# A change to a kernel

A Trainium2 kernel in raw Bass. Each change is traced through the code before it is run; then its result is given, and at the end why.

## The inputs

From the reference program:

~~~python
kernel_name = 'mk_decoder_postln_d1_seqx_r4_22f595'
~~~

The reference program's inputs, by name, type and shape:

~~~text
x: float32 [8, 256, 256]
ctx_768: float32 [8, 77, 192]
L0_attn_W_qkv: float32 [256, 768]
L0_attn_W_out: float32 [256, 256]
L0_xattn_Wq: float32 [256, 256]
L0_xattn_bq: float32 [256]
L0_xattn_Wk: float32 [192, 256]
L0_xattn_bk: float32 [256]
L0_xattn_Wv: float32 [192, 256]
L0_xattn_bv: float32 [256]
L0_ffn_expert_sel: float32 [32, 256]
L0_ffn_keys: float32 [32, 256, 128]
L0_ffn_values: float32 [32, 128, 256]
~~~

## The kernel

This version passes the check below. Parts that the changes do not touch are left out, as marked.

~~~python
from contextlib import ExitStack
import concourse.bass as bass
from concourse import mybir
F32 = mybir.dt.float32
BF16 = mybir.dt.bfloat16
I32 = mybir.dt.int32
U32 = mybir.dt.uint32
ALU = mybir.AluOpType
ACT = mybir.ActivationFunctionType
AX = mybir.AxisListType
P = 128
NEG = -1.0e30
MAGIC = 12582912.0
LN_EPS = 1e-5
def decoder_layer(nc, x, ctx_in, w_qkv, w_out, wq, bq, wk, bk, wv, bv, expert_sel, keys, values, out, rows_dram, parts_dram):
    B, S, D = x.shape
    LK, TXT = ctx_in.shape[1:]
    NE, _, ES = keys.shape
    TOPK, HEADS, DH, WIN = 4, 16, 16, 64
    DC = D // P
    TB = S // P
    NT = B * TB
    PAIRS = HEADS // 2
    HC = HEADS // DC
    GP = PAIRS // DC
    NQ = S // WIN
    NG = NQ * DC
# ... lines 28 to 30 left out
    ROW = D + 2
# ... lines 32 to 37 left out
    with ExitStack() as stack:
        def sb(name, shape, dt=F32):
            return stack.enter_context(nc.sbuf_tensor(name, shape, dt))
        def ps(name):
            return stack.enter_context(nc.psum_tensor(name, [P, 512], F32))
        def sem(name):
            return stack.enter_context(nc.semaphore(name))
# ... lines 45 to 53 left out
        row_id = sb("row_id", [P, TB, TOPK], I32)
        eps_col = sb("eps_col", [P, 1])
# ... lines 56 to 58 left out
        wq_sb = sb("wq_sb", [P, DC, D])
        wk_sb = sb("wk_sb", [P, D])
        wk2_sb = sb("wk2_sb", [TXT2, D])
        wv_sb = sb("wv_sb", [P, D])
        wv2_sb = sb("wv2_sb", [TXT2, D])
        bq_sb = sb("bq_sb", [P, DC])
        bk_sb = sb("bk_sb", [P, DC])
        bv_sb = sb("bv_sb", [LK, D])
        sel_rows = sb("sel_rows", [NE, D])
        sel_t = sb("sel_t", [P, DC, NE])
        keys_sb = sb("keys_sb", [P, NE, DC, ES])
# ... lines 70 to 79 left out
        qx = sb("qx", [P, DC * NQ, HC, WIN])
        kt = sb("kt", [P, DC, S])
        vw = sb("vw", [P, 3, PAIRS, VC])
# ... lines 83 to 88 left out
        r1 = sb("r1", [P, TB, D])
        x1 = sb("x1", [P, TB, D])
# ... lines 91 to 102 left out
        p2 = sb("p2", [P, TB, LK])
        p2t = sb("p2t", [LK, TB, P])
        r2 = sb("r2", [P, TB, D])
        xs = sb("xs", [P, TB, TOPK, ROW])
        x2t = sb("x2t", [P, DC, S])
# ... lines 108 to 110 left out
        top_v = sb("top_v", [P, TB, 8])
        top_i = sb("top_i", [P, TB, 8], U32)
        top_f = sb("top_f", [P, TB, TOPK])
        onehot = sb("onehot", [P, TB * TOPK, NE])
        picked = sb("picked", [P, TB, NE], BF16)
        so_far = sb("so_far", [P, NE], BF16)
        place = sb("place", [P, TB, NE])
# ... lines 118 to 123 stand in the diff
        bank_o = ps("bank_o")
        bank_m = [ps(f"bank_m{i}") for i in range(3)]
        JOBS = ["xt", "q", "k", "v", "at", "op", "x2t", "x1t", "lg", "cq", "rk", "cs", "p2t", "co"]
        LATE = {**{j: 0 for j in ("xt", "q", "k", "v")},
                **{j: 1 for j in ("at", "op", "x1t", "cq", "cs", "p2t", "co")},
                **{j: 2 for j in ("x2t", "lg", "rk")}}
        job_bank = {j: bank_m[n % 3] for n, j in enumerate(JOBS)}
        done = {j: sem("pe_" + j) for j in JOBS}
        freed = {j: sem("free_" + j) for j in JOBS}
        wqkv_in = [sem(f"wqkv_in{i}") for i in range(3)]
        ctx_loaded = sem("ctx_loaded")
        weights_in = sem("weights_in")
# ... lines 136 to 143 left out
        slot_step = sem("slot_step")
        ln3_step = sem("ln3_step")
        stats_done = sem("stats_done")
# ... lines 147 to 170 left out
        x2_kept = sem("x2_kept")
# ... lines 172 to 174 left out
        slots_done = sem("slots_done")
        scattered = sem("scattered")
        pads_in = sem("pads_in")
        out_in = sem("out_in")
# ... lines 179 to 190 stand in the diff
        tile_at = sb("tile_at", [P, NE])
        ended = sb("ended", [P, NE])
        its_expert = sb("its_expert", [P, NE])
        tile_row = sb("tile_row", [P, NE])
# ... lines 195 to 197 left out
        row_tab = sb("row_tab", [1, NTILES], I32)
        exp_tab = sb("exp_tab", [1, NTILES], I32)
# ... lines 200 to 209 left out
        h_ready = sem("h_ready")
        y_done = sem("y_done")
        y_copied = sem("y_copied")
        y_sent = [sem(f"y_sent{i}") for i in range(RING)]
# ... lines 214 to 230 stand in the diff
            if not isinstance(n, int) or n > 0:
                eng.wait_ge(s, n)
            if not isinstance(n, int):
                eng.sem_inc(passed[eng_name(eng)], 1)
        def eng_name(eng):
            return str(eng.engine)
        def bank_free(eng, job, b):
# ... lines 238 to 240 left out
            w(eng, freed[last], min(count, B) if isinstance(b, int) else count)
        class Steps:
            def __init__(self, eng, s, per):
                self.eng, self.sem, self.per = eng, s, per
            def begin(self, b):
                self.base, self.n = b * self.per, 0
            def link(self, ins):
                self.n += 1
                ins.then_inc(self.sem, 1)
                self.eng.wait_ge(self.sem, self.base + self.n)
            def end(self):
                assert self.n == self.per, (self.n, self.per)
# ... lines 253 to 262 left out
        def _(sp):
            def x_of(b):
                return x[bass.ds(b, 1)].rearrange("a (t p) d -> p (a t) d", p=P)
            sp.dma_start(xf[:], x_of(0)).then_inc(xf_in, 16)
            for i in range(3):
                sp.dma_start(wqkv_sb[:, :, i * D:i * D + D], w_qkv[:, i * D:i * D + D].rearrange("(c p) n -> p c n", p=P))\
# ... lines 269 to 287 stand in the diff
                for j in range(HC):
                    sp.dma_start(qx[DH * j:DH * j + DH, :, j, :],
                                 qt[DH * j:DH * j + DH, :, :].rearrange("p c (n q) -> p (c n) q", q=WIN)).then_inc(qx_in[j // 2], 16)
# ... lines 291 to 293 left out
            def next_x(b):
                w(sp, done["xt"], b)
                sp.dma_start(xf[:], x_of(b)).then_inc(xf_in, 16)
            def next_residual(b):
                w(sp, freed["op"], b)
# ... lines 299 to 305 stand in the diff
                for c in range(DC):
                    sp.dma_start(keys_sb[:, e, c, :], keys[e, c * P:c * P + P, :].rearrange("e p f -> p e f"))\
                        .then_inc(experts_in, 16)
                sp.dma_start(values_sb[:, e, :], values[e].rearrange("e f v -> f e v")).then_inc(experts_in, 16)
                sp.dma_start(rows_dram.rearrange("(e r) d -> r e d", e=NE)[0:P, e],
                             pad_rows[:].unsqueeze(1).broadcast_to([P, EB, ROW])).then_inc(pads_in, 16)
# ... lines 312 to 321 left out
            with sp.Fori(2, B - 1) as b:
# ... lines 323 to 335 left out
            w(sp, scattered, 16 * TB * TOPK * B)
            def rows_of(i, k):
                w(sp, gx_done, i - RING + 1)
                w(sp, ids_kept, i - RING + 1)
                for j in range(2):
                    r = sp.value_load(row_tab[0:1, bass.ds(i * 2 + j, 1)], min_val=0, max_val=(NE - 1) * SEG + SEG - P)
                    sp.dma_start(xg[k][:, j, :], rows_dram[bass.ds(r, P), :]).then_inc(xg_in[k], 16)
            for k in range(RING):
                rows_of(k, k)
            with sp.Fori(1, NP2 // RING) as m:
# ... lines 346 to 350 left out
            def parts_of(t, k):
                w(sp, half_done, t - PR + 1)
                sp.dma_start(parts_sb[k], parts[bass.ds(t, 1)].rearrange("a p k d -> (a p) k d")).then_inc(parts_in[k], 16)
# ... lines 354 to 359 left out
            for q in range(NT // QT):
                w(sp, out_ready, QT * (q + 1))
                sp.dma_start(out_tiles[:, QT * q:QT * q + QT, :], x2_all[:, QT * q:QT * q + QT, :]).then_inc(out_in, 16)
            w(sp, out_in, 16 * (NT // QT))
        @block.gpsimd
        def _(pool):
            count = [0]
            def link(ins):
                count[0] += 1
                ins.then_inc(chain_p, 1)
                w(pool, chain_p, count[0])
# ... lines 371 to 379 left out
            for h in range(2):
                q = slice(WIN * h, WIN * h + WIN)
# ... lines 382 to 393 left out
            link(pool.memset(eps_col[:], LN_EPS))
            link(pool.iota(e_index[:], pattern=[[0, TB * TOPK], [1, NE]], base=0, channel_multiplier=0,
# ... lines 396 to 398 left out
            link(pool.iota(row_id[:], pattern=[[P * TOPK, TB], [1, TOPK]], base=0, channel_multiplier=TOPK))
# ... lines 400 to 404 left out
            pool.iota(pad_rows[:, D:D + 1].bitcast(I32), pattern=[[0, 1]], base=PAD_ID, channel_multiplier=0)\
                .then_inc(consts, 1)
            def scatter(b):
                w(pool, slots_done, b + 1)
# ... lines 409 to 418 stand in the diff
                    pool.indirect_dma_start(parts_dram, bass.IndirectOffsetOnAxis(ap=id_gate[k][:, j, 0:1].bitcast(U32), axis=0),
                                            yb[k][:, j, :], None, bounds_check=B * S * TOPK - 1,
                                            oob_is_err=False).then_inc(y_sent[k], 16)
            with pool.Fori(0, NP2 // RING) as m:
                for k in range(RING):
# ... lines 424 to 431 stand in the diff
            with pool.Fori(1, NT // PR) as m:
                for k in range(PR):
                    halves(m * PR + k, k, m)
        @block.tensor
# ... lines 436 to 442 stand in the diff
                        pe.transpose(bank_s[1 + h][:, i * LK:i * LK + LK], ctx_sb[:, n, 0:P], ident[0:LK, 0:LK])
                        pe.transpose([bank_t, bank_o][h][0:TXT2, i * LK:i * LK + LK], ctx_sb[:, n, P:TXT], ident[0:LK, 0:LK])
                for c in range(DC):
                    o = bank_s[1][:, HB * LK + c * NE:HB * LK + c * NE + NE]
                    last = pe.transpose(o, sel_rows[:, c * P:c * P + P], ident[0:NE, 0:NE])
                last.then_inc(ctx_turned, 1)
            def make_context(i):
# ... lines 450 to 453 left out
                if i < B // 2:
                    for n in range(2 * i, 2 * i + 2):
                        o = bank[0:LK, n % 2 * D:n % 2 * D + D]
                        pe.matmul(o, ctx_t[:, n * LK:n * LK + LK], wv_sb[:], start=True, stop=False)
                        last = pe.matmul(o, ctx2_t[:, n * LK:n * LK + LK], wv2_sb[:], start=False, stop=True)
                else:
                    c, h = (i - B // 2) // 2, i % 2
                    o = bank[:, 0:HB * LK]
                    f = slice(h * HB * LK, (h + 1) * HB * LK)
                    pe.matmul(o, wk_sb[:, c * P:c * P + P], ctx_t[:, f], start=True, stop=False)
                    last = pe.matmul(o, wk2_sb[:, c * P:c * P + P], ctx2_t[:, f], start=False, stop=True)
                last.then_inc(ctx_made, 1)
            def turn(job, b, src):
                bank_free(pe, job, b)
                for c in range(DC):
                    for t in range(TB):
                        o = job_bank[job][:, c * S + t * P:c * S + t * P + P]
                        last = pe.transpose(o, src(t, c), ident[:])
                last.then_inc(done[job], 1)
            def project(job, b, weights, src):
# ... lines 474 to 478 left out
                last.then_inc(done[job], 1)
            def project_rows(job, b, src, weights):
# ... lines 481 to 485 left out
                last.then_inc(done[job], 1)
            def score(b, g):
                qb, c = g // DC, g % DC
                k0, kw = keys_of(qb)
                n = b * NG + g
# ... lines 491 to 494 left out
                for a in range(GP):
                    if g == 0:
                        pe.wait_ge(qx_in[a], b * 32 + 32)
                    last = pe.matmul(o[:, a * kw:a * kw + kw], qx[:, c * NQ + qb, 2 * a:2 * a + 2, :].rearrange("p h q -> p (h q)"),
                                     kt[:, c, k0:k0 + kw], start=False, stop=True, skip_group_check=True)
                last.then_inc(s_ready, 1)
            def turn_probs(b, g):
                kw = keys_of(g // DC)[1]
                n = b * NG + g
# ... lines 504 to 508 left out
            def attend(b, g):
                qb, c = g // DC, g % DC
                kw = keys_of(qb)[1]
                n = b * NG + g
                window = [0, 0, 2, 1][qb]
                pe.wait_ge(pt_done, n + 1)
                w(pe, norm_done, 2 * n)
                if g == 0:
                    pe.wait_ge(freed["v"], b + 1)
                if g == 2 * DC:
                    pe.wait_ge(vw_in, b * 32 + 32)
                for a in range(GP):
                    last = pe.matmul(bank_o[:, a * VC:a * VC + VC], pt[g % 2][0:kw, a * P:a * P + P],
                                     vw[0:kw, window, c * GP + a, :], start=True, stop=True)
                last.then_inc(pv_done, 1)
            def round_(b, front, tail, late):
                t1, t2 = b - 1, b - 2
                first = isinstance(b, int) and b == 0
                if front:
                    pe.wait_ge(xf_in, b * 16 + 16)
# ... lines 529 to 541 stand in the diff
                    if first:
                        pe.wait_ge(wqkv_in[1], 16)
                    project("k", b, lambda k, c: wqkv_sb[:, k, D + c * P:D + c * P + P], xt)
                if tail:
                    attend(t1, NG - 1)
# ... lines 547 to 550 left out
                if tail:
                    bank_free(pe, "at", b)
                    pe.wait_ge(norm_done, t1 * (2 * NG) + 2 * NG)
                    for qb in range(NQ):
                        last = pe.transpose(job_bank["at"][:, qb * P:qb * P + P], att[:, qb, :], ident[:])
                    last.then_inc(done["at"], 1)
                if first:
                    turn_context()
                    pe.wait_ge(consts, 1)
                if front:
                    pe.wait_ge(freed["k"], b + 1)
# ... lines 562 to 568 stand in the diff
                    project_rows("op", b, att_t, lambda k: wo_sb[:, k, :])
                if front:
                    score(b, 1)
                if first:
# ... lines 573 to 579 stand in the diff
                if first:
                    make_context(2)
                for g in range(3, NG):
                    if front:
                        score(b, g)
                        turn_probs(b, g - 2)
                        attend(b, g - 3)
                    if first:
                        make_context(g)
                    if late and g == 4:
                        pe.wait_ge(freed["x2t"], t2 + 1)
                        bank_free(pe, "lg", b)
                        for t in range(TB):
                            for k in range(DC):
                                last = pe.matmul(job_bank["lg"][:, t * NE:t * NE + NE], x2t[:, k, t * P:t * P + P],
                                                 sel_t[:, k, :], start=(k == 0), stop=(k == DC - 1))
                        last.then_inc(done["lg"], 1)
                    if late and g == 5:
                        bank_free(pe, "rk", b)
                        pe.wait_ge(picked_done, t2 + 1)
# ... lines 600 to 604 left out
                        pe.matmul(o[:, NE:2 * NE], ones_bf[:], so_far[:], start=False, stop=True).then_inc(done["rk"], 1)
                    if not tail:
                        continue
                    if g == 3:
                        pe.wait_ge(x1_done, t1 * TB + TB)
                        turn("x1t", b, lambda t, c: x1[:, t, c * P:c * P + P])
                    if g == 4:
                        pe.wait_ge(freed["x1t"], t1 + 1)
                        project("cq", b, lambda k, c: wq_sb[:, k, c * P:c * P + P], x1t)
                    if g == 5:
                        bank_free(pe, "cs", b)
                        pe.wait_ge(freed["cq"], t1 + 1)
                        for t in range(TB):
                            for k in range(DC):
                                last = pe.matmul(job_bank["cs"][:, t * LK:t * LK + LK], q2t[:, k, t * P:t * P + P],
                                                 k2t[:, k, bass.ds(t1 * LK, LK)], start=(k == 0), stop=(k == DC - 1))
                        last.then_inc(done["cs"], 1)
                    if g == 6:
                        bank_free(pe, "p2t", b)
                        w(pe, freed["cs"], t1 + 1)
                        for t in range(TB):
                            last = pe.transpose(job_bank["p2t"][0:LK, t * P:t * P + P], p2[:, t, :], ident[:])
                        last.then_inc(done["p2t"], 1)
                    if g == 7:
                        bank_free(pe, "co", b)
                        pe.wait_ge(freed["p2t"], t1 + 1)
                        for t in range(TB):
                            last = pe.matmul(job_bank["co"][:, t * D:t * D + D], p2t[:, t, :],
                                             v2[:, bass.ds(t1, 1), :].rearrange("k a d -> k (a d)"), start=True, stop=True)
                        last.then_inc(done["co"], 1)
# ... lines 635 to 640 stand in the diff
                round_(b, True, True, True)
            round_(B, False, True, True)
            round_(B + 1, False, False, True)
            pe.wait_ge(freed["rk"], B)
            pe.wait_ge(slots_done, B)
# ... lines 646 to 652 left out
            def tiles(s, k):
                if not isinstance(s, int) or s < NP2:
# ... lines 655 to 662 left out
                if not isinstance(s, int) or 1 <= s <= NP2:
# ... lines 664 to 673 left out
                if not isinstance(s, int) or 2 <= s <= NP2 + 1:
# ... lines 675 to 677 left out
                    for j in range(2):
                        e = pe.value_load(exp_tab[0:1, bass.ds(i * 2 + j, 1)], min_val=0, max_val=NE - 1)
                        last = pe.matmul(bank_y[u][:, j * D:j * D + D], ht[u][:, j, :],
                                         values_sb[:, bass.ds(e, 1), :], start=True, stop=True)
# ... lines 682 to 690 left out
        def _(act):
# ... lines 692 to 703 left out
            def evict(job, t, dst, src=None):
                act.wait_ge(done[job], t + 1)
                act.activation(dst, job_bank[job][:, 0:DC * S] if src is None else src, ACT.Copy).then_inc(freed[job], 1)
            def rstd(which, t, mv, buf):
                act.wait_ge(var_done[which], t * TB + TB)
                act.activation(buf[:, 1, :], mv[:, :, 1], ACT.Ln, bias=eps_col[:]).then_inc(ln_done[which], 1)
                act.wait_ge(ln_done[which], t + 1)
                act.activation(buf[:, 2, :], buf[:, 1, :], ACT.Exp, scale=-0.5).then_inc(rstd_done[which], 1)
            def round_(b, front, tail, late):
                t1, t2 = b - 1, b - 2
# ... lines 714 to 721 left out
                if late:
                    rstd(1, t2, mv2, lnv2)
                if tail:
                    probs_copy(t1, NG - 1)
# ... lines 726 to 733 left out
                if late:
                    evict("x2t", t2, x2t[:].rearrange("p c s -> p (c s)"))
# ... lines 736 to 738 left out
                for g in range(3, NG):
# ... lines 740 to 742 left out
                    if late and g == 4:
                        act.wait_ge(done["lg"], t2 + 1)
                        act.activation(ex[:].rearrange("p t e -> p (t e)"), job_bank["lg"][:, 0:TB * NE], ACT.Exp, scale=-1.0)\
# ... lines 746 to 750 left out
                    if g == 4:
                        act.wait_ge(done["cq"], t1 + 1)
                        for c in range(DC):
                            ins = act.activation(q2t[:, c, :], job_bank["cq"][:, c * S:c * S + S], ACT.Identity,
                                                 bias=bq_sb[:, c:c + 1])
                        ins.then_inc(freed["cq"], 1)
                    if g == 5:
                        act.wait_ge(cneg_done, t1 + 1)
                        for t in range(TB):
                            ins = act.activation(p2[:, t, :], job_bank["cs"][:, t * LK:t * LK + LK], ACT.Exp,
                                                 bias=cneg[:, t:t + 1], scale=D ** -0.5, accum_out=csum[:, t:t + 1])
                        ins.then_inc(freed["cs"], 1)
                    if g == 6:
# ... lines 764 to 769 stand in the diff
                round_(b, True, True, True)
            round_(B, False, True, True)
            round_(B + 1, False, False, True)
            w(act, tables, 2)
            def keys_of_pair(i, par):
                w(act, h_done, i - 1)
                for j in range(2):
                    e = act.value_load(exp_tab[0:1, bass.ds(i * 2 + j, 1)], min_val=0, max_val=NE - 1)
                    ins = act.activation(expert_keys[par][:, j, :],
                                         keys_sb[:, bass.ds(e, 1), :, :].rearrange("p a c f -> p (a c f)"), ACT.Copy)
                ins.then_inc(keys_ready, 1)
            def tiles(i, par, more=True):
                if more:
                    keys_of_pair(i + 1, (par + 1) % 2)
                act.wait_ge(h_done, i + 1)
                w(act, y_done, i - 1)
                act.activation(ht[par][:].rearrange("p j t -> p (j t)"), [bank_t, bank_m[0]][par][:, 0:2 * P], ACT.Relu).then_inc(h_ready, 1)
            keys_of_pair(0, 0)
            tiles(0, 0)
            tiles(1, 1)
            with act.Fori(1, NP2 // 2 - 1) as m:
                tiles(m * 2, 0)
# ... lines 792 to 803 stand in the diff
            dve.memset(qx[:], 0.0).then_inc(qx_cleared, 1)
            def keep_context():
                dve.wait_ge(ctx_turned, 1)
                for h in range(2):
                    f = slice(h * HB * LK, (h + 1) * HB * LK)
# ... lines 809 to 815 stand in the diff
                if i < B // 2:
                    dve.tensor_tensor(out=v2[:, 2 * i:2 * i + 2, :], in0=bank[0:LK, :].rearrange("k (n d) -> k n d", n=2),
                                      in1=bv_sb[:].unsqueeze(1).broadcast_to([LK, 2, D]), op=ALU.add).then_inc(ctx_added, 1)
                else:
                    c, h = (i - B // 2) // 2, i % 2
                    dve.tensor_scalar(k2t[:, c, h * HB * LK:(h + 1) * HB * LK], bank[:, 0:HB * LK],
                                      bk_sb[:, c:c + 1], None, ALU.add).then_inc(ctx_added, 1)
            def soft_max(b, g):
                kw = keys_of(g // DC)[1]
                n = b * NG + g
# ... lines 826 to 830 left out
                dve.tensor_tensor(out=pb[g % SG][:, 0:GP * kw].rearrange("p (a j) -> p a j", a=GP), in0=s3,
                                  in1=mx[g % SG][:].unsqueeze(2).broadcast_to([P, GP, kw]), op=ALU.subtract)\
                    .then_inc(sub_done, 1)
            def normalise(b, g):
                qb, c = g // DC, g % DC
                n = b * NG + g
# ... lines 837 to 839 left out
                if g == 0:
                    w(dve, done["at"], b)
                dve.wait_ge(rs_done, n + 1)
                a3 = att[:, qb, c * GP * DH:(c + 1) * GP * DH].rearrange("p (a d) -> p a d", a=GP)
                for h in range(2):
                    q = slice(WIN * h, WIN * h + WIN)
                    dve.tensor_tensor(out=a3[q], in0=o3[q, :, h * DH:h * DH + DH],
                                      in1=rs[g % 2][q].unsqueeze(2).broadcast_to([WIN, GP, DH]), op=ALU.mult)\
                        .then_inc(norm_done, 1)
            ln1 = Steps(dve, ln1_step, TB + 4)
            ln2 = Steps(dve, ln2_step, 2 * TB + 4)
            tk = Steps(dve, topk_step, 10)
            sl = Steps(dve, slot_step, 4)
            def statistics(steps, which, r, st, mv, buf):
                for t in range(TB):
                    ins = dve.bn_stats(st[:, t, :], r[:, t, :])
# ... lines 856 to 861 left out
                for t in range(TB):
                    dve.bn_aggr(mv[:, t, :], st[:, t, :]).then_inc(var_done[which], 1)
            def sharpen(steps, which, t, mv, buf):
# ... lines 865 to 869 left out
                steps.link(dve.scalar_tensor_tensor(out=buf[:, 5, :], in0=buf[:, 4, :], scalar=1.5, in1=buf[:, 2, :],
                                                    op0=ALU.add, op1=ALU.mult))
            def out_residual(t1):
                ln1.begin(t1)
                dve.wait_ge(done["op"], t1 + 1)
                dve.wait_ge(xr_in, t1 * 16 + 16)
                dve.tensor_tensor(out=r1[:].rearrange("p t d -> p (t d)"), in0=job_bank["op"][:],
                                  in1=xr[:].rearrange("p t d -> p (t d)"), op=ALU.add).then_inc(freed["op"], 1)
                dve.wait_ge(freed["op"], t1 + 1)
                statistics(ln1, 0, r1, st1, mv1, lnv)
            def layer_norm1(t1):
                sharpen(ln1, 0, t1, mv1, lnv)
                w(dve, done["x1t"], t1)
                for t in range(TB):
                    ins = dve.tensor_scalar(x1[:, t, :], r1[:, t, :], mv1[:, t, 0:1], lnv[:, 5, t:t + 1],
                                            ALU.subtract, ALU.mult)
                    ins.then_inc(x1_done, 1)
                ln1.n += 2
            def cross_max(t1):
                dve.wait_ge(done["cs"], t1 + 1)
                dve.tensor_reduce(cmx[:], job_bank["cs"][:, 0:TB * LK].rearrange("p (t k) -> p t k", t=TB), AX.X,
                                  ALU.max).then_inc(cmx_done, 1)
                dve.wait_ge(cmx_done, t1 + 1)
                dve.tensor_scalar(cneg[:], cmx[:], -(D ** -0.5), None, ALU.mult).then_inc(cneg_done, 1)
            def cross_residual(t1):
                ln2.begin(t1)
                dve.wait_ge(freed["cs"], t1 + 1)
                ln2.link(dve.reciprocal(crec[:], csum[:]))
                dve.wait_ge(done["co"], t1 + 1)
                for t in range(TB):
                    ins = dve.scalar_tensor_tensor(out=r2[:, t, :], in0=job_bank["co"][:, t * D:t * D + D],
                                                   scalar=crec[:, t:t + 1], in1=x1[:, t, :], op0=ALU.mult, op1=ALU.add)
# ... lines 902 to 908 left out
                statistics(ln2, 1, r2, st2, mv2, lnv2)
            def layer_norm2(t2):
                ln2.begin(t2)
# ... lines 912 to 922 stand in the diff
                dve.wait_ge(freed["lg"], t2 + 1)
                tk.link(dve.tensor_scalar(ex1[:], ex[:], 1.0, None, ALU.add))
                tk.link(dve.reciprocal(gates[:], ex1[:]))
                w(dve, tk.sem, tk.base + tk.n)
                for t in range(TB):
                    ins = dve.max(top_v[:, t, :], gates[:, t, :])
                    if t == TB - 1:
                        tk.link(ins)
                    else:
                        ins.then_inc(tk.sem, 1)
                        tk.n += 1
                w(dve, tk.sem, tk.base + tk.n)
                for t in range(TB):
                    ins = dve.max_index(top_i[:, t, :], top_v[:, t, :], gates[:, t, :])
                    if t == TB - 1:
                        tk.link(ins)
                    else:
                        ins.then_inc(tk.sem, 1)
                        tk.n += 1
                tk.link(dve.tensor_copy(top_f[:], top_i[:, :, 0:TOPK]))
                tk.link(dve.tensor_tensor(out=onehot[:], in0=e_index[:],
                                          in1=top_f[:].rearrange("p t k -> p (t k)").unsqueeze(2).broadcast_to([P, TB * TOPK, NE]),
                                          op=ALU.is_equal))
# ... lines 946 to 954 stand in the diff
                sl.begin(t2)
                dve.wait_ge(done["rk"], t2 + 1)
                dve.tensor_tensor(out=place[:].rearrange("p t e -> p (t e)"), in0=job_bank["rk"][:, 0:TB * NE],
                                  in1=e_start[:].rearrange("p t e -> p (t e)"), op=ALU.add).then_inc(freed["rk"], 1)
                dve.wait_ge(freed["rk"], t2 + 1)
                with nc.allow_low_precision("small whole numbers"):
                    sl.link(dve.tensor_tensor(out=so_far[:], in0=so_far[:], in1=picked[:, 0, :], op=ALU.add))
                    sl.link(dve.tensor_tensor(out=so_far[:], in0=so_far[:], in1=picked[:, 1, :], op=ALU.add))
                sl.link(dve.tensor_tensor(out=prod[:].rearrange("p (t k) e -> p t k e", t=TB),
# ... lines 964 to 970 stand in the diff
                first = isinstance(b, int) and b == 0
                if tail:
                    normalise(t1, NG - 3)
                    normalise(t1, NG - 2)
                if front:
                    dve.wait_ge(done["k"], b + 1)
                    dve.tensor_copy(kt[:].rearrange("p c s -> p (c s)"), job_bank["k"][:]).then_inc(freed["k"], 1)
                if tail:
                    normalise(t1, NG - 1)
                if front:
                    if first:
                        dve.wait_ge(consts, 1)
                    dve.wait_ge(done["v"], b + 1)
                    w(dve, vw_in, b * 32)
                    dve.tensor_copy(vw[:, 0:TB, :, 0:2 * DH],
                                    job_bank["v"][:].rearrange("p (t a v) -> p t a v", t=TB, a=PAIRS)).then_inc(freed["v"], 1)
                if first:
                    keep_context()
                if late:
                    layer_norm2(t2)
# ... lines 991 to 1006 left out
                for g in range(3, NG):
# ... lines 1008 to 1032 left out
            tb.link(dve.tensor_scalar(tiles_of[:], tiles_of[:], MAGIC, None, ALU.add))
            tb.link(dve.tensor_scalar(tiles_of[:], tiles_of[:], MAGIC, None, ALU.subtract))
            tb.link(dve.tensor_tensor_scan(tiles_end[:], tiles_of[:], zeros[:], 0.0, ALU.add, ALU.add))
            tb.link(dve.tensor_scalar(ended[:], tiles_end[:], tile_no[:, 0:1], None, ALU.is_le))
            tb.link(dve.tensor_tensor(out=tiles_of[:], in0=tiles_end[:], in1=tiles_of[:], op=ALU.subtract))
            tb.link(dve.tensor_scalar(tiles_of[:], tiles_of[:], tile_no[:, 0:1], None, ALU.is_le))
            tb.link(dve.tensor_tensor(out=its_expert[:], in0=tiles_of[:], in1=ended[:], op=ALU.subtract))
            tb.link(dve.tensor_tensor(out=tile_at[:], in0=counts, in1=e_start[:, 0, :], op=ALU.add))
            tb.link(dve.scalar_tensor_tensor(out=tile_at[:], in0=tiles_end[:], scalar=-float(P), in1=tile_at[:],
                                             op0=ALU.mult, op1=ALU.add))
            tb.link(dve.scalar_tensor_tensor(out=tile_row[:], in0=tile_at[:], scalar=tile_no[:, 1:2], in1=its_expert[:],
                                             op0=ALU.add, op1=ALU.mult))
            tb.link(dve.tensor_tensor(out=tile_exp[:], in0=e_index[:, 0, :], in1=its_expert[:], op=ALU.mult))
            tb.link(dve.tensor_reduce(tile_col[:, 0:1], tile_row[:], AX.X, ALU.add))
            tb.link(dve.tensor_reduce(tile_col[:, 1:2], tile_exp[:], AX.X, ALU.add))
# ... lines 1048 to 1051 left out
            def tiles(s, k):
                u = k % 2
                if not isinstance(s, int) or s < NP2:
# ... lines 1055 to 1059 left out
                    dve.tensor_copy(id_gate[k][:].bitcast(I32), xg[k][:, :, D:D + 2].bitcast(I32)).then_inc(ids_kept, 1)
                if not isinstance(s, int) or s >= 2:
# ... lines 1062 to 1064 left out
                    for j in range(2):
                        ins = dve.tensor_scalar(yb[q][:, j, :], bank_m[1 + u][:, j * D:j * D + D], id_gate[q][:, j, 1:2], None,
                                                ALU.mult)
                    ins.then_inc(y_copied, 1)
            for s in range(RING):
                tiles(s, s)
            with dve.Fori(1, NP2 // RING) as m:
                for k in range(RING):
# ... lines 1073 to 1122 stand in the diff
    import numpy as np
    import concourse.bacc as bacc
    from concourse.bass_utils import run_bass_kernel_spmd as run
    nc = bacc.Bacc("TRN2", target_bir_lowering=False, num_devices=1)
# ... lines 1127 to 1139 left out
~~~

## The check

Each version is built for the chip and then run in the instruction-level simulator with its race detector on. The run must end, and the outputs must be finite and agree with the reference within bounds. A version can fail by a data race, a semaphore race, a deadlock, NaN or inf, wrong values, a read of memory that it has not written, or a refusal by the build. The simulator fills memory that was never written with NaN and refuses most reads of bytes that still belong to an earlier tile.

## Change 1, to the kernel above

~~~diff
--- before.py
+++ after.py
@@ -118,6 +118,7 @@
         prod = sb("prod", [P, TB * TOPK, NE])
         slot_f = sb("slot_f", [P, TB * TOPK])
         slot = sb("slot", [P, TB * TOPK], U32)
+        slot_last = sb("slot_last", [P, TB * TOPK], U32)
         x2_all = sb("x2_all", [P, NT, D])
         bank_s = [ps(f"bank_s{i}") for i in range(SG)]
         bank_t = ps("bank_t")
@@ -179,12 +180,17 @@
         def room(t, at, shape):
             flat = t[:].rearrange("p a b -> p (a b)")[:, at:at + shape[0] * shape[1]]
             return flat.rearrange("p (a b) -> p a b", a=shape[0])
+        spare = qx[:].rearrange("p n h q -> p (n h q)")
+        xs_last = spare[:, 0:TB * TOPK * ROW].rearrange("p (t k r) -> p t k r", t=TB, k=TOPK)
+        def xs_of(b):
+            return xs_last if isinstance(b, int) and b == B - 1 else xs[:]
+        def slot_of(b):
+            return slot_last if isinstance(b, int) and b == B - 1 else slot
         xg = [sb(f"xg{i}", [P, 2, ROW])[:] for i in range(2)] + [room(wqkv_sb, i * 2 * ROW, (2, ROW)) for i in range(2)]
         id_gate = [sb(f"id_gate{i}", [P, 2, 2]) for i in range(RING)]
         xgt = [t[:].rearrange("p a b -> p (a b)").rearrange("p (j c f) -> p j c f", j=2, c=DC) for t in (x1t, q2t)]
         expert_keys = [xt, qt]
         ht = [sb(f"ht{i}", [P, 2, P]) for i in range(2)]
-        spare = qx[:].rearrange("p n h q -> p (n h q)")
         yb = [spare[:, i * 2 * D:(i + 1) * 2 * D].rearrange("p (j d) -> p j d", j=2) for i in range(RING)]
         tiles_of = sb("tiles_of", [P, NE])
         tiles_end = sb("tiles_end", [P, NE])
@@ -214,17 +220,18 @@
         PR = 4
         QT = 4
         parts_sb = [spare[:, i * TOPK * D:(i + 1) * TOPK * D].rearrange("p (k d) -> p k d", k=TOPK) for i in range(PR)]
-        half = [kt, r1]
-        quarter = [x1[:, i, :] for i in range(2)]
+        expert_room = keys_sb[:].rearrange("p e c f -> p (e c f)")
+        half = [expert_room[:, i * 4 * D:(i + 1) * 4 * D].rearrange("p (t k d) -> p t k d", t=2, k=2) for i in range(2)]
+        quarter = [x1, r1]
         st3 = sb("st3", [P, NT, 6])
-        ln3 = sb("ln3", [P, 8, NT])
-        mean3 = sb("mean3", [P, NT])
+        mv3 = sb("mv3", [P, NT, 2])
+        ln3 = sb("ln3", [P, 7, NT])
         parts_in = [sem(f"parts_in{i}") for i in range(PR)]
         half_done = sem("half_done")
         sum_step = sem("sum_step")
         var3_done = sem("var3_done")
         rstd3_done = sem("rstd3_done")
-        mean3_done = sem("mean3_done")
+        shift_done = sem("shift_done")
         out_ready = sem("out_ready")
         passed = {}
         def w(eng, s, n):
@@ -269,19 +276,19 @@
                     .then_inc(wqkv_in[i], 16)
             sp.dma_start(ctx_sb[:], ctx_in.rearrange("b k t -> k b t")).then_inc(ctx_loaded, 16)
             sp.dma_start(sel_rows[:], expert_sel).then_inc(ctx_loaded, 16)
+            sp.dma_start(wk_sb[:], wk[0:P, :]).then_inc(ctx_loaded, 16)
+            sp.dma_start(wk2_sb[:], wk[P:TXT, :]).then_inc(ctx_loaded, 16)
+            sp.dma_start(wv_sb[:], wv[0:P, :]).then_inc(ctx_loaded, 16)
+            sp.dma_start(wv2_sb[:], wv[P:TXT, :]).then_inc(ctx_loaded, 16)
+            sp.dma_start(bv_sb[:], bv.partition_broadcast(LK)).then_inc(ctx_loaded, 16)
+            sp.dma_start(bk_sb[:], bk.rearrange("(c p) -> p c", p=P), allow_slow_non_contiguous=True).then_inc(ctx_loaded, 16)
             def load_weights():
-                sp.dma_start(wk_sb[:], wk[0:P, :]).then_inc(weights_in, 16)
-                sp.dma_start(wk2_sb[:], wk[P:TXT, :]).then_inc(weights_in, 16)
-                sp.dma_start(wv_sb[:], wv[0:P, :]).then_inc(weights_in, 16)
-                sp.dma_start(wv2_sb[:], wv[P:TXT, :]).then_inc(weights_in, 16)
-                sp.dma_start(bk_sb[:], bk.rearrange("(c p) -> p c", p=P), allow_slow_non_contiguous=True).then_inc(weights_in, 16)
-                sp.dma_start(bq_sb[:], bq.rearrange("(c p) -> p c", p=P), allow_slow_non_contiguous=True).then_inc(weights_in, 16)
-                sp.dma_start(bv_sb[:], bv.partition_broadcast(LK)).then_inc(weights_in, 16)
-                sp.dma_start(wq_sb[:], wq.rearrange("(c p) n -> p c n", p=P)).then_inc(weights_in, 16)
                 w_heads = w_out.rearrange("(a r d) n -> a d r n", r=2, d=DH)
                 for a in range(PAIRS):
                     sp.dma_start(wo_sb[DH * a:DH * a + DH], w_heads[a]).then_inc(weights_in, 16)
                 sp.dma_start(xr[:], x_of(0)).then_inc(xr_in, 16)
+                sp.dma_start(wq_sb[:], wq.rearrange("(c p) n -> p c n", p=P)).then_inc(weights_in, 16)
+                sp.dma_start(bq_sb[:], bq.rearrange("(c p) -> p c", p=P), allow_slow_non_contiguous=True).then_inc(weights_in, 16)
             def spread(b):
                 w(sp, freed["q"], b + 1)
                 w(sp, s_ready, NG * b)
@@ -299,7 +306,7 @@
                 sp.dma_start(xr[:], x_of(b)).then_inc(xr_in, 16)
             def keep_x2(b):
                 w(sp, x2_done, TB * (b + 1))
-                sp.dma_start(x2_all[:, bass.ds(b * TB, TB), :], xs[:, :, 0, 0:D]).then_inc(x2_kept, 16)
+                sp.dma_start(x2_all[:, bass.ds(b * TB, TB), :], xs_of(b)[:, :, 0, 0:D]).then_inc(x2_kept, 16)
             EB = NE // B
             def experts_of(b):
                 e = bass.ds(b * EB, EB)
@@ -409,10 +416,11 @@
                 for t in range(TB):
                     for k in range(TOPK):
                         n = t * TOPK + k
-                        pool.indirect_dma_start(rows_dram, bass.IndirectOffsetOnAxis(ap=slot[:, n:n + 1], axis=0),
-                                                xs[:, t, k, :], None).then_inc(scattered, 16)
-            with pool.Fori(0, B) as b:
+                        pool.indirect_dma_start(rows_dram, bass.IndirectOffsetOnAxis(ap=slot_of(b)[:, n:n + 1], axis=0),
+                                                xs_of(b)[:, t, k, :], None).then_inc(scattered, 16)
+            with pool.Fori(0, B - 1) as b:
                 scatter(b)
+            scatter(B - 1)
             def send(i, k):
                 w(pool, y_copied, i + 1)
                 for j in range(2):
@@ -424,8 +432,8 @@
                     send(m * RING + k, k)
             def halves(t, k, m):
                 w(pool, parts_in[k], m * 16 + 16)
-                w(pool, sum_step, (t - 1) * 2)
-                pool.tensor_tensor(out=half[k % 2][:], in0=parts_sb[k][:, 0:2, :], in1=parts_sb[k][:, 2:4, :],
+                w(pool, sum_step, t - k % 2 - 2)
+                pool.tensor_tensor(out=half[k // 2][:, k % 2, :, :], in0=parts_sb[k][:, 0:2, :], in1=parts_sb[k][:, 2:4, :],
                                    op=ALU.add).then_inc(half_done, 1)
             for k in range(PR):
                 halves(k, k, 0)
@@ -436,7 +444,7 @@
         def _(pe):
             HB = B // 2
             def turn_context():
-                pe.wait_ge(ctx_loaded, 32)
+                pe.wait_ge(ctx_loaded, 16 * 8)
                 for h in range(2):
                     for i in range(HB):
                         n = h * HB + i
@@ -529,13 +537,13 @@
                     turn("xt", b, lambda t, c: xf[:, t, c * P:c * P + P])
                 if tail:
                     turn_probs(t1, NG - 2)
-                    attend(t1, NG - 3)
                 if front:
                     pe.wait_ge(freed["xt"], b + 1)
                     if first:
                         pe.wait_ge(wqkv_in[0], 16)
                     project("q", b, lambda k, c: wqkv_sb[:, k, c * P:c * P + P], xt)
                 if tail:
+                    attend(t1, NG - 3)
                     turn_probs(t1, NG - 1)
                     attend(t1, NG - 2)
                 if front:
@@ -562,7 +570,6 @@
                     score(b, 0)
                 if first:
                     pe.wait_ge(ctx_kept, 5)
-                    pe.wait_ge(weights_in, 16 * (8 + PAIRS))
                     make_context(0)
                 if tail:
                     pe.wait_ge(freed["at"], t1 + 1)
@@ -573,7 +580,7 @@
                     make_context(1)
                 if late:
                     pe.wait_ge(x2_done, t2 * TB + TB)
-                    turn("x2t", b, lambda t, c: xs[:, t, 0, c * P:c * P + P])
+                    turn("x2t", b, lambda t, c: xs_of(t2)[:, t, 0, c * P:c * P + P])
                 if front:
                     score(b, 2)
                     turn_probs(b, 0)
@@ -635,6 +642,7 @@
             pe.wait_ge(ident_ready, 1)
             round_(0, True, False, False)
             pe.wait_ge(ctx_added, B)
+            pe.wait_ge(weights_in, 16 * (2 + PAIRS))
             round_(1, True, True, False)
             round_(2, True, True, True)
             with pe.Fori(3, B) as b:
@@ -764,6 +772,7 @@
                         evict("p2t", t1, p2t[:].rearrange("k t p -> k (t p)"), job_bank["p2t"][0:LK, 0:TB * P])
             act.preload_act_table_set("natural_log_exp_and_others")
             round_(0, True, False, False)
+            act.wait_ge(weights_in, 16 * (2 + PAIRS))
             round_(1, True, True, False)
             round_(2, True, True, True)
             with act.Fori(3, B) as b:
@@ -792,12 +801,22 @@
                 tiles(m * 2 + 1, 1)
             tiles(NP2 - 2, 0)
             tiles(NP2 - 1, 1, more=False)
+            def last_rstd(q):
+                f = slice(QT * q, QT * q + QT)
+                act.wait_ge(var3_done, QT * q + QT)
+                act.activation(ln3[:, 0, f], mv3[:, f, 1], ACT.Ln, bias=eps_col[:]).then_inc(rstd3_done, 1)
+                act.wait_ge(rstd3_done, 2 * q + 1)
+                act.activation(ln3[:, 1, f], ln3[:, 0, f], ACT.Exp, scale=-0.5).then_inc(rstd3_done, 1)
+            def last_rows(q):
+                act.wait_ge(shift_done, q + 1)
+                for t in range(QT * q, QT * q + QT):
+                    act.activation(x2_all[:, t, :], x2_all[:, t, :], ACT.Identity, scale=ln3[:, 5, t:t + 1],
+                                   bias=ln3[:, 6, t:t + 1]).then_inc(out_ready, 1)
             for q in range(NT // QT):
-                f = slice(QT * q, QT * q + QT)
-                act.wait_ge(var3_done, q + 1)
-                act.activation(ln3[:, 4, f], ln3[:, 3, f], ACT.Ln).then_inc(rstd3_done, 1)
-                act.wait_ge(rstd3_done, 2 * q + 1)
-                act.activation(ln3[:, 5, f], ln3[:, 4, f], ACT.Exp, scale=-0.5).then_inc(rstd3_done, 1)
+                last_rstd(q)
+                if q > 0:
+                    last_rows(q - 1)
+            last_rows(NT // QT - 1)
         @block.vector
         def _(dve):
             HB = B // 2
@@ -809,7 +828,7 @@
                     dve.tensor_copy(ctx_t[:, f], bank_s[1 + h][:, 0:HB * LK]).then_inc(ctx_kept, 1)
                     dve.tensor_copy(ctx2_t[:, f], [bank_t, bank_o][h][0:TXT2, 0:HB * LK]).then_inc(ctx_kept, 1)
                 dve.tensor_copy(sel_t[:].rearrange("p c e -> p (c e)"), bank_s[1][:, HB * LK:HB * LK + DC * NE]).then_inc(ctx_kept, 1)
-                dve.wait_ge(weights_in, 16 * (8 + PAIRS))
+                dve.wait_ge(ctx_loaded, 16 * 8)
             def add_bias(i):
                 dve.wait_ge(ctx_made, i + 1)
                 bank = ctx_piece(i)
@@ -912,11 +931,12 @@
                 ln2.n = 2 * TB
                 sharpen(ln2, 1, t2, mv2, lnv2)
                 ln2.end()
-                w(dve, scattered, t2 * (16 * TB * TOPK))
-                w(dve, x2_kept, t2 * 16)
-                w(dve, done["x2t"], t2)
+                if not isinstance(t2, int) or t2 < B - 1:
+                    w(dve, scattered, t2 * (16 * TB * TOPK))
+                    w(dve, x2_kept, t2 * 16)
+                    w(dve, done["x2t"], t2)
                 for t in range(TB):
-                    dve.tensor_scalar(xs[:, t, :, 0:D], r2[:, t, :].unsqueeze(1).broadcast_to([P, TOPK, D]),
+                    dve.tensor_scalar(xs_of(t2)[:, t, :, 0:D], r2[:, t, :].unsqueeze(1).broadcast_to([P, TOPK, D]),
                                       mv2[:, t, 0:1], lnv2[:, 5, t:t + 1], ALU.subtract, ALU.mult).then_inc(x2_done, 1)
             def top_experts(t2):
                 tk.begin(t2)
@@ -946,9 +966,9 @@
                 with nc.allow_low_precision("zeros and ones"):
                     dve.tensor_reduce(picked[:], onehot[:].rearrange("p (t k) e -> p t e k", t=TB), AX.X, ALU.add)\
                         .then_inc(picked_done, 1)
-                dve.tensor_copy(xs[:, :, :, D + 1:D + 2], top_v[:, :, 0:TOPK].unsqueeze(3)).then_inc(tk.sem, 1)
+                dve.tensor_copy(xs_of(t2)[:, :, :, D + 1:D + 2], top_v[:, :, 0:TOPK].unsqueeze(3)).then_inc(tk.sem, 1)
                 tk.n += 1
-                tk.link(dve.tensor_copy(xs[:, :, :, D:D + 1].bitcast(I32), row_id[:].unsqueeze(3)))
+                tk.link(dve.tensor_copy(xs_of(t2)[:, :, :, D:D + 1].bitcast(I32), row_id[:].unsqueeze(3)))
                 dve.tensor_scalar(row_id[:], row_id[:], S * TOPK, None, ALU.add).then_inc(row_id_done, 1)
                 tk.end()
             def rows(t2):
@@ -964,7 +984,7 @@
                                           in0=onehot[:].rearrange("p (t k) e -> p t k e", t=TB),
                                           in1=place[:].unsqueeze(2).broadcast_to([P, TB, TOPK, NE]), op=ALU.mult))
                 sl.link(dve.tensor_reduce(slot_f[:], prod[:], AX.X, ALU.add))
-                dve.tensor_copy(slot[:], slot_f[:]).then_inc(slots_done, 1)
+                dve.tensor_copy(slot_of(t2)[:], slot_f[:]).then_inc(slots_done, 1)
                 sl.end()
             def round_(b, front, tail, late):
                 t1, t2 = b - 1, b - 2
@@ -1073,50 +1093,44 @@
                     tiles(m * RING + k, k)
             for s in range(NP2, NP2 + 2):
                 tiles(s, s % RING)
+            l3 = Steps(dve, ln3_step, 4)
             def sums(t):
-                par = t % 2
-                dve.wait_ge(half_done, t + 1)
-                dve.tensor_tensor(out=quarter[par], in0=half[par][:, 0, :], in1=half[par][:, 1, :], op=ALU.add)\
+                par = t // 2 % 2
+                dve.wait_ge(half_done, t + 2)
+                dve.tensor_tensor(out=quarter[par][:], in0=half[par][:, :, 0, :], in1=half[par][:, :, 1, :], op=ALU.add)\
                     .then_inc(sum_step, 1)
-                dve.wait_ge(sum_step, t * 2 + 1)
-                dve.tensor_tensor(out=x2_all[:, t, :], in0=quarter[par], in1=x2_all[:, t, :], op=ALU.add).then_inc(sum_step, 1)
-                dve.wait_ge(sum_step, t * 2 + 2)
-                dve.bn_stats(st3[:, t, :], x2_all[:, t, :]).then_inc(stats_done, 1)
-            l3 = Steps(dve, ln3_step, 8)
+                dve.wait_ge(sum_step, t + 1)
+                dve.tensor_tensor(out=x2_all[:, t:t + 2, :], in0=quarter[par][:], in1=x2_all[:, t:t + 2, :], op=ALU.add)\
+                    .then_inc(sum_step, 1)
+                dve.wait_ge(sum_step, t + 2)
+                for i in range(t, t + 2):
+                    dve.bn_stats(st3[:, i, :], x2_all[:, i, :]).then_inc(stats_done, 1)
             def variance(q):
+                dve.wait_ge(stats_done, QT * q + QT)
+                for t in range(QT * q, QT * q + QT):
+                    dve.bn_aggr(mv3[:, t, :], st3[:, t, :]).then_inc(var3_done, 1)
+            def scale_and_shift(q):
                 f = slice(QT * q, QT * q + QT)
                 l3.begin(q)
-                dve.wait_ge(stats_done, QT * q + QT)
-                l3.link(dve.tensor_tensor(out=ln3[:, 0, f], in0=st3[:, f, 1], in1=st3[:, f, 4], op=ALU.add))
-                l3.link(dve.tensor_tensor(out=ln3[:, 1, f], in0=st3[:, f, 1], in1=st3[:, f, 4], op=ALU.subtract))
-                l3.link(dve.tensor_tensor(out=ln3[:, 2, f], in0=st3[:, f, 2], in1=st3[:, f, 5], op=ALU.add))
-                l3.link(dve.scalar_tensor_tensor(out=ln3[:, 1, f], in0=ln3[:, 1, f], scalar=0.25, in1=ln3[:, 1, f],
+                dve.wait_ge(var3_done, QT * q + QT)
+                dve.wait_ge(rstd3_done, 2 * q + 2)
+                l3.link(dve.tensor_scalar(ln3[:, 2, f], mv3[:, f, 1], LN_EPS, None, ALU.add))
+                l3.link(dve.tensor_tensor(out=ln3[:, 3, f], in0=ln3[:, 1, f], in1=ln3[:, 1, f], op=ALU.mult))
+                l3.link(dve.scalar_tensor_tensor(out=ln3[:, 4, f], in0=ln3[:, 3, f], scalar=-0.5, in1=ln3[:, 2, f],
                                                  op0=ALU.mult, op1=ALU.mult))
-                l3.link(dve.tensor_scalar(ln3[:, 2, f], ln3[:, 2, f], 1.0 / D, LN_EPS, ALU.mult, ALU.add))
-                dve.tensor_tensor(out=ln3[:, 3, f], in0=ln3[:, 1, f], in1=ln3[:, 2, f], op=ALU.add).then_inc(var3_done, 1)
-            def normalise_rows(q):
-                f = slice(QT * q, QT * q + QT)
-                dve.wait_ge(var3_done, q + 1)
-                dve.wait_ge(rstd3_done, 2 * q + 2)
-                l3.begin(q)
-                l3.n = 5
-                l3.link(dve.tensor_tensor(out=ln3[:, 6, f], in0=ln3[:, 5, f], in1=ln3[:, 5, f], op=ALU.mult))
-                l3.link(dve.scalar_tensor_tensor(out=ln3[:, 7, f], in0=ln3[:, 6, f], scalar=-0.5, in1=ln3[:, 3, f],
-                                                 op0=ALU.mult, op1=ALU.mult))
-                l3.link(dve.scalar_tensor_tensor(out=ln3[:, 6, f], in0=ln3[:, 7, f], scalar=1.5, in1=ln3[:, 5, f],
+                l3.link(dve.scalar_tensor_tensor(out=ln3[:, 5, f], in0=ln3[:, 4, f], scalar=1.5, in1=ln3[:, 1, f],
                                                  op0=ALU.add, op1=ALU.mult))
                 l3.end()
-                dve.tensor_scalar(mean3[:, f], ln3[:, 0, f], 0.5, None, ALU.mult).then_inc(mean3_done, 1)
-                dve.wait_ge(mean3_done, q + 1)
-                for t in range(QT * q, QT * q + QT):
-                    dve.tensor_scalar(x2_all[:, t, :], x2_all[:, t, :], mean3[:, t:t + 1], ln3[:, 6, t:t + 1],
-                                      ALU.subtract, ALU.mult).then_inc(out_ready, 1)
+                dve.scalar_tensor_tensor(out=ln3[:, 6, f], in0=mv3[:, f, 0], scalar=-1.0, in1=ln3[:, 5, f],
+                                         op0=ALU.mult, op1=ALU.mult).then_inc(shift_done, 1)
             dve.wait_ge(x2_kept, 16 * B)
             for q in range(NT // QT):
-                for t in range(QT * q, QT * q + QT):
+                for t in range(QT * q, QT * q + QT, 2):
                     sums(t)
                 variance(q)
-                normalise_rows(q)
+                if q > 0:
+                    scale_and_shift(q - 1)
+            scale_and_shift(NT // QT - 1)
 _INS = ["x", "ctx_768", "L0_attn_W_qkv", "L0_attn_W_out", "L0_xattn_Wq", "L0_xattn_bq", "L0_xattn_Wk", "L0_xattn_bk",
         "L0_xattn_Wv", "L0_xattn_bv", "L0_ffn_expert_sel", "L0_ffn_keys", "L0_ffn_values"]
 def kernel(**inputs):
~~~

### Trace

1. Hunks in order.
- `slot_last` is a new [P, 8] U32 buffer.
- `spare` moves up; `xs_last` is a view of `qx`; `xs_of` and `slot_of` choose by batch.
- `half` moves to `keys_sb`, `quarter` to whole `x1`, `r1`; `mv3`, a 7-row `ln3` and `shift_done` replace `mean3` and `mean3_done`.
- Six weight loads move to `ctx_loaded`; wo, wq, bq stay on `weights_in`.
- `keep_x2`, scatter, the x2t transpose, `layer_norm2`, the gate and id copies and the slot copy use the chosen buffers.
- The Pool loop becomes 0..B-2 plus an integer B-1.
- `halves` changes its wait and destination.
- PE waits for 128 on `ctx_loaded`; `attend(t1, NG - 3)` moves behind project q; the weight wait moves after round 0 on PE, and ACT gains one there.
- ACT gains `last_rstd` and `last_rows`. DVE sums pairs, aggregates with `bn_aggr`, and makes scale and shift.

2. Sizes. `window = [0, 0, 2, 1][qb]` gives NQ = 4, so S = 256 and TB = 2. The two-block context code and the [P, D] = [P, DC*P] layouts fit DC = 2, D = 256, NG = 8. Contexts 0 to 7 are made and `ctx_added` reaches B, so B = 8 and NT = 16. PAIRS = 8, ROW = 258. `qx` has 8*8*64 = 4096 floats per partition; `xs_last` takes 2*4*258 = 2064. It fits.

3. Weight counts. `ctx_loaded` receives ctx, sel_rows, wk, wk2, wv, wv2, bv, bk: eight DMAs, 128. PE waits before transposing, DVE at the end of `keep_context`, before `add_bias`. `weights_in` receives 8 wo pieces, wq and bq: 160 = 16 * (2 + 8). Op and cq first occur in round 1, after the PE wait, and `bq_sb` is read by ACT after its own wait. Full totals are awaited, so completion order among DMAs is irrelevant.

4. Can the moved attend deadlock? Project q needs `freed["xt"]`, its bank and weights. q is job 1, on bank_m[1]; the bank's last user is co of the previous round, whose DVE read does not need this tail attend. The following `turn_probs(t1, NG - 1)` still comes after attend NG-3. The ACT order in lines 714 to 721 is left out, but the printed `probs_copy(t1, NG - 1)`, which reuses the pt buffer of NG-3, stands after them. Nothing printed forms a cycle.

5. Which batches use `xs_last`? Symbolic rounds have t2 at most B-3 and take `xs`. Round B has integer t2 = 6, also `xs`. Round B+1 has t2 = 7, so DVE writes `xs_last` and `slot_last`, and PE transposes `xs_last`. Pool's integer scatter(7) matches. The keep_x2 call sites are left out; an integer argument would match too.

6. Are old `qx` reads finished when DVE writes `xs_last`? The last scores are those of batch 7 in round 7; softmax consumes their `s_ready` in DVE order, and the spread DMAs were awaited by PE through `qx_in`. The skipped waits guarded `xs` and `slot`, which this batch no longer writes. This write is ordered.

7. What follows in those bytes? `yb[i]` is `spare[:, i * 2 * D:(i + 1) * 2 * D]`, floats 0 to 2047 over four slots. `xs_last` covers 0 to 2063. yb[0] is floats 0..511, and `xs_last[:, 0, 0, 0:D]` is floats 0..255. The row for t = 1, k = 0 starts at 1032 and ends at 1287, inside yb[2], 1024..1535. So DVE's gate multiplication into yb overwrites bytes of the last x2 rows.

8. Readers of `xs_last` are three. Scatter: SP executes `w(sp, scattered, 16 * TB * TOPK * B)` before any xg load, and xg_in, PE and h then lead to the first yb write; ordered. PE x2t: PE is past it before lg and rk of that round; ordered. The third is `sp.dma_start(x2_all[...], xs_of(b)[:, :, 0, 0:D]).then_inc(x2_kept, 16)`. The only semaphore it increments is `x2_kept`.

9. Who waits for `x2_kept` = 128 before yb is written? `layer_norm2` waits for at most t2*16, and t2 = 7 skips even that; it would only cover 112. The printed wait `dve.wait_ge(x2_kept, 16 * B)` stands after `for s in range(NP2, NP2 + 2): tiles(s, s % RING)`, that is after every yb write. SP issues keep_x2(7), then waits for `scattered`, a different semaphore incremented by Pool's DMAs. Then SP loads xg on its own queue.

10. Could SP's issue order close it? The Trainium skill's DMA page says completion is not FIFO per issuing engine, and that only the completion semaphore gives an ordering. Whether an xg_in completion establishes that the earlier copy has finished stays open. Before the change the copy read `xs`, which yb does not touch, so the late wait sufficed. Lines 323 to 335, 646 to 652, 1008 to 1032, 1055 to 1059 and 1062 to 1064 are left out and could hold a wait; none printed does. In time the copy starts well before eight scatters and probably ends first, but no printed edge says so.

11. Final sums. Pool t = 0..3 uses halves 0,0,1,1. At t = 4 and 5 it waits for `sum_step` 2, reached by sums(0); at 6 and 7 for 4, reached by sums(2); at 14 and 15 for 12, by sums(10). sums(14) waits for half_done 16 and ends at 16. Each reuse is covered, and Pool never needs a later pair. `half` needs 8*256 = 2048 floats of `keys_sb`; DC*ES is 256 and `max` takes eight gates, so NE >= 8 fits. The last key reads precede all parts through ACT, PE, DVE and the y DMAs.

12. Final norm. `var3_done` rises once per tile, 4 for q = 0 and 16 at the end. `rstd3_done` rises only from ACT, 2 per q; an early 4 does not hurt a DVE wait for 2. DVE makes variance 0, variance 1, then shift 0; ACT makes rstd 0, rstd 1, rows 0. No cycle. Steps has exactly 4 links. The scale is r*(1.5 - 0.5*r²*(v+eps)) and the shift is -mean*scale, which is correct. `out_ready` gains 4 per quarter, matching SP. ACT's in-place rows follow sums and statistics through `shift_done`. Scale and bias are [P, 1] SBUF operands, which the Trainium skill's ScalarE page permits.

13. Weighing. Counts, arithmetic and operands close. What stays open is the DMA read of `xs_last` by the last x2 copy against DVE's yb writes in the same `qx` bytes, with the `x2_kept` wait placed after them. Values would probably survive in time, so the race detector is the expected first reporter. The forecast is a data race, with doubt from unseen lines.

Verdict before the run: it fails with a data race (chance of passing: 40 in 100).

### Result

The version passed the check.

## Why change 1 passed

A near version failed with a data race:

~~~text
RaceCondition: Single-core race (core 0)
WRITE(slot) without proper synchronization with prior op READ(slot) that updates scattered to 784, but this WRITE only waited on scattered >= 768.
Prior Instruction I-688 :  PL DMACopy out=[dt.float32@rows_set:[[258, 69632], [1, 258]]] in=[dt.float32@xs_set:[[2064, 128], [1, 258]], dt.uint32@slot_set:[[8, 128], [1, 1]], R[Pool_last_index_686]] queue=qPoolDynamic mode=Copy oob_is_err=True cce_op=AluOpType.bypass single_packet=False ant_dge_precooked=False  update:S[scattered]+=16
[cut]
~~~

From that version to this one:

~~~diff
--- before.py
+++ after.py
@@ -119,4 +119,5 @@
         slot_f = sb("slot_f", [P, TB * TOPK])
         slot = sb("slot", [P, TB * TOPK], U32)
+        slot_last = sb("slot_last", [P, TB * TOPK], U32)
         x2_all = sb("x2_all", [P, NT, D])
         bank_s = [ps(f"bank_s{i}") for i in range(SG)]
@@ -184,4 +185,6 @@
         def xs_of(b):
             return xs_last if isinstance(b, int) and b == B - 1 else xs[:]
+        def slot_of(b):
+            return slot_last if isinstance(b, int) and b == B - 1 else slot
         xg = [sb(f"xg{i}", [P, 2, ROW])[:] for i in range(2)] + [room(wqkv_sb, i * 2 * ROW, (2, ROW)) for i in range(2)]
         id_gate = [sb(f"id_gate{i}", [P, 2, 2]) for i in range(RING)]
@@ -414,5 +417,5 @@
                     for k in range(TOPK):
                         n = t * TOPK + k
-                        pool.indirect_dma_start(rows_dram, bass.IndirectOffsetOnAxis(ap=slot[:, n:n + 1], axis=0),
+                        pool.indirect_dma_start(rows_dram, bass.IndirectOffsetOnAxis(ap=slot_of(b)[:, n:n + 1], axis=0),
                                                 xs_of(b)[:, t, k, :], None).then_inc(scattered, 16)
             with pool.Fori(0, B - 1) as b:
@@ -982,5 +985,5 @@
                                           in1=place[:].unsqueeze(2).broadcast_to([P, TB, TOPK, NE]), op=ALU.mult))
                 sl.link(dve.tensor_reduce(slot_f[:], prod[:], AX.X, ALU.add))
-                dve.tensor_copy(slot[:], slot_f[:]).then_inc(slots_done, 1)
+                dve.tensor_copy(slot_of(t2)[:], slot_f[:]).then_inc(slots_done, 1)
                 sl.end()
             def round_(b, front, tail, late):
~~~

The easiest place to break is the last batch, where `layer_norm2` skips its three waits under `if not isinstance(t2, int) or t2 < B - 1:`. `w(dve, scattered, t2 * (16 * TB * TOPK))` protected both `xs` and `slot`, since each scatter reads both.

With B = 8 and 128 per batch, DVE's last such wait is for t2 = 6, at 768. That covers batches 0 to 5. The near version moved the last rows to `xs_last` but still wrote indices with `dve.tensor_copy(slot[:], slot_f[:])`. Its message says the write waited only for 768, while I-688 reads `slot` and raises `scattered` to 784. That is the 49th scatter, the first of batch 6. It runs only after `slots_done` has reached 7, so the write that follows it is batch 7's.

Here `dve.tensor_copy(slot_of(t2)[:], slot_f[:])` writes `slot_last`, and `ap=slot_of(b)[:, n:n + 1]` reads it in the peeled `scatter(B - 1)`. No earlier scatter touches that buffer, and `w(pool, slots_done, b + 1)` orders its read after the write. The rule, from message and code, is that a DVE rewrite of bytes that DMAs read needs a wait covering the completion of every such read.

The last x2 copy reads `xs_last`, which overlaps `yb`. The run reports nothing there; no printed wait on `x2_kept` orders it.

The trace in hindsight. Step 6 reached the right reason: the skipped waits guarded `xs` and `slot`, "which this batch no longer writes". It gave no counts; 6 * 128 = 768 against 896 after batch 6 would have shown why `slot_last` is needed.

Steps 8 to 10 produced the wrong forecast. The overlap is real, and 7 * 16 = 112 was counted correctly. But step 13 turned "no printed wait" into an expected detector report, assuming that nothing else orders the copy of `xs_last` before `yb` is written. No printed wait on `x2_kept` proves that order, and that does not prove its absence. The step should have stayed open with less weight.

The skill's DMA page does say that completion is not FIFO per issuing engine. The simulator's pass does not prove an order on the chip; that was not run.

To carry over. When a peeled last iteration drops a wait because its data moved to a fresh buffer, list every buffer the awaited DMAs read, index operands included, and check that each has moved too. An overlap whose guarding wait may lie in unprinted lines is an open question, not a finding.
